# Attention layer with a shared expert and eight routed experts

A Trainium2 kernel in raw Bass, and a series of changes to it. Each change is traced through the code, then its result is given.

The kernel runs attention and routing batch by batch, scatters one payload row per token into the DRAM buffer `scr`, and then works through `NSLOT` = 23 slots of 128 rows, each belonging to one expert. Expert weights sit in a ring of three buffers, `exq["hi"]` and `exq["lo"]`: ACT and DVE fill it with experts 0 to 2, and `pool` overwrites it with experts 3 to 7. `tables` computes on DVE the running slot totals `cu`, each slot's expert `es` and its ring index. Two counting semaphores tie the engines together at run time: `s_exp` counts experts placed in the ring and is awaited by PE in `load`, while `s_slot` counts finished slots, after one first mark from a memset in `tables`, and is awaited by `pool` in `gate`. Other order comes from each engine's program order and from the token lists that each `Queue` entry carries.

## The inputs

The reference program's inputs, by name, type and shape:

~~~text
L0_attn_x: float32 [8, 256, 256]
L0_attn_w_down_q: float32 [192, 256]
L0_attn_b_down_q: float32 [192]
L0_attn_w_up_q: float32 [256, 192]
L0_attn_b_up_q: float32 [256]
L0_attn_w_down_kv: float32 [64, 256]
L0_attn_b_down_kv: float32 [64]
L0_attn_w_up_k: float32 [256, 64]
L0_attn_b_up_k: float32 [256]
L0_attn_w_up_v: float32 [256, 64]
L0_attn_b_up_v: float32 [256]
L0_attn_wq_r: float32 [256, 192]
L0_attn_bq_r: float32 [256]
L0_attn_wk_r: float32 [256, 64]
L0_attn_bk_r: float32 [256]
L0_attn_wo: float32 [256, 256]
L0_attn_bo: float32 [256]
L0_ffn_router_w: float32 [8, 256]
L0_ffn_gate_up_proj: float32 [8, 256, 1024]
L0_ffn_down_proj: float32 [8, 512, 256]
L0_ffn_shared_gate_w: float32 [256, 512]
L0_ffn_shared_up_w: float32 [256, 512]
L0_ffn_shared_down_w: float32 [512, 256]
~~~

## The kernel

This version passes the check below. Parts that the changes do not touch are left out, as marked.

~~~python
from contextlib import ExitStack
import numpy as np
import concourse.bass as bass
from concourse import mybir
ALU = mybir.AluOpType
ACT = mybir.ActivationFunctionType
AX = mybir.AxisListType.X
F32 = mybir.dt.float32
F32R = mybir.dt.float32r
BF16 = mybir.dt.bfloat16
F16 = mybir.dt.float16
I32 = mybir.dt.int32
U32 = mybir.dt.uint32
P = 128
B, S, D = 8, 256, 256
H, HD = 16, 16
DQ, DKV = 192, 64
T = B * S
E, FI = 8, 512
KT = D // P
FK = FI // P
NSLOT = T // P + E - 1
NRING = 3
EPS = 1e-5
THETA = 10000.0
UH = 8
UNITS = B * 2
NSTK = 3
KS = 3 * HD
VC = HD + 1
VW = 3 * VC
PVW = 2 * VC
ROW = 772
REG = T + P
C_H, C_X, C_Y, C_ID = 0, D, 2 * D, 3 * D
BIG = float(1 << 20)
W_COLS = {}
def _cols(table, names):
    at = 0
    for name, n in names:
        table[name] = (at, at + n)
        at += n
    return at
NW = _cols(W_COLS, [("dn0", 256), ("dn1", 256), ("tq", 128), ("tq2", 128), ("tk2", 128),
                    ("qa", 128), ("qa2", 128), ("ka2", 128), ("qb", 128), ("qb2", 128), ("kb2", 128),
                    ("v2", 256), ("wo0", 256), ("wo1", 256), ("r0", 8), ("r1", 8)])
NR = 6 * 128
R_AT = W_COLS["qa"][0]
G_COLS = {}
NG = _cols(G_COLS, [("g0", FI), ("g1", FI), ("u0", FI), ("u1", FI), ("d0", D), ("d1", D), ("d2", D), ("d3", D)])
K_COLS = {}
NK = _cols(K_COLS, [("tab", S), ("selq", P), ("selk", P), ("ident", P), ("lt", P), ("w8", E), ("ebase", E),
                    ("slot", NSLOT), ("row", NSLOT), ("tok", T // P)])
B_COLS = {n: i for i, n in enumerate(["ct0", "ct1", "qa", "ka", "qb", "kb", "rqa", "rka", "rqb", "rkb", "t"])}
def rope_tables():
    with np.errstate(over="ignore", divide="ignore"):
        exps = np.arange(0, D, 2, dtype=np.float32)
        tn = np.float32(1.0) / (np.float32(THETA) ** exps / np.float32(D))
        ang = np.outer(np.arange(S, dtype=np.float32), tn).astype(np.float32)
    cos, sin = np.cos(ang), np.sin(ang)
    turns = np.nonzero((cos != 1).any(0) | (sin != 0).any(0))[0]
    return cos, sin, 2 * (int(turns.max()) + 1)
NROT = rope_tables()[2]
PERM = [np.array([HD * (UH * half + h) + d for d in range(HD) for h in range(UH)]) for half in range(2)]
class Queue:
    def __init__(self, sem):
        self.sem, self.n, self.items = sem, 0, []
    def __call__(self, fn, *after):
        self.items.append((fn, after, None))
        self.n += 1
        return (self.sem, self.n)
    def dma(self, fn, slot, *after):
        self.items.append((fn, after, slot))
        slot.n += 16
        return (slot.sem, slot.n)
    def mark(self, fn, flag, *after):
        self.items.append((fn, after, flag))
        flag.n += 1
        return (flag.sem, flag.n)
    def raw(self, fn, *after):
        self.items.append((fn, after, False))
    def run(self, eng):
        seen = {}
        for fn, after, own in self.items:
# ... lines 85 to 89 left out
            ins = fn(eng)
            if own is None:
                ins.then_inc(self.sem, 1)
            elif own:
                ins.then_inc(own.sem, own.by)
class Slot:
    def __init__(self, sem, by=16):
        self.sem, self.by, self.n = sem, by, 0
class Ring:
    def __init__(self, bufs):
        self.bufs, self.idle = list(bufs), [(i, []) for i in range(len(bufs))]
    def ready(self):
        return bool(self.idle)
    def take(self):
        i, toks = self.idle.pop(0)
        return i, self.bufs[i], toks
    def give(self, i, *toks):
        self.idle.append((i, list(toks)))
def weave(gens):
    live = [[g, n, 0] for g, n in gens]
    while live:
        live.sort(key=lambda x: (x[2] + 0.5) / x[1])
        for x in live:
            try:
                blocked = next(x[0])
            except StopIteration:
                live.remove(x)
                break
            if not blocked:
                x[2] += 1
                break
        else:
            raise RuntimeError("no buffer for any part")
def build(nc, x, wts, bcol, brow, shw, gate_up, down, cst, out):
    with ExitStack() as top:
        top.enter_context(nc.allow_low_precision("operands are split into exact parts"))
        _build(nc, top, x, wts, bcol, brow, shw, gate_up, down, cst, out)
def _build(nc, top, x, wts, bcol, brow, shw, gate_up, down, cst, out):
    def sem(name):
        return top.enter_context(nc.semaphore(name))
    pe, act, dve, pool, sp = (Queue(sem(f"done_{n}")) for n in ("pe", "act", "dve", "pool", "sp"))
    slots = {}
    def slot(name):
        if name not in slots:
            slots[name] = Slot(sem("dma_" + name))
        return slots[name]
    def sb_in(ctx, side=None):
        return lambda name, shape, dt: ctx.enter_context(nc.sbuf_tensor(name, shape, dt, side=side))
    psum = [top.enter_context(nc.psum_tensor(f"bank{i}", [P, 512], F32)) for i in range(8)]
    scr = nc.dram_tensor("scr", [E * REG, ROW], F32, kind="Internal").ap()
    keep = sb_in(top)
    kc = keep("kc", [P, NK], F32)
    small = keep("small", [P, 2560], F32)
    small_at = [0]
    ohb = [keep(f"ohb{i}", [P, 2, E], BF16) for i in range(2)]
    ht_y = keep("ht_y", [P, 2, D], F32)
    one_buf = keep("one_buf", [P, 1], F32)
    gate_buf = keep("gate_buf", [P, E], F32)
    zero = keep("zero", [P, ROW], F32)
    tab_buf = keep("tab_buf", [P, 3, NSLOT, E], F32)
    def tiny(n):
        a = small_at[0]
        small_at[0] += n
        assert small_at[0] <= 2560
        return small[:, a:a + n]
    def k(name, r0=0, r1=P):
        a, b = K_COLS[name]
        return kc[r0:r1, a:b]
    def mm(o, l, r, start, stop, *after):
        return pe(lambda e: e.matmul(o, l, r, start=start, stop=stop), *after)
    def mms(o, pairs, *after):
        for i, (l, r) in enumerate(pairs):
            t = mm(o, l, r, i == 0, i == len(pairs) - 1, *(after if i == 0 else ()))
        return t
    def tr(o, i, *after):
        n = i.shape[0]
        return pe(lambda e: e.transpose(o, i, k("ident", 0, n)[:, 0:n]), *after)
    def a_copy(o, i, *after):
        return act(lambda e: e.activation(o, i, ACT.Copy), *after)
    def a_bias(o, i, b, *after):
        return act(lambda e: e.activation(o, i, ACT.Identity, bias=b), *after)
    def a_affine(o, i, b, s, *after):
        return act(lambda e: e.activation(o, i, ACT.Identity, bias=b, scale=s), *after)
    def tt(q, o, a, b, op, *after):
        return q(lambda e: e.tensor_tensor(o, a, b, op), *after)
    def ts(q, o, a, s1, s2, op0, op1, *after):
        if op1 is None:
            return q(lambda e: e.tensor_scalar(o, a, s1, None, op0), *after)
        return q(lambda e: e.tensor_scalar(o, a, s1, s2, op0, op1), *after)
    def stt(q, o, a, s, b, op0, op1, *after):
        return q(lambda e: e.scalar_tensor_tensor(out=o, in0=a, scalar=s, in1=b, op0=op0, op1=op1), *after)
    def red(o, i, op, *after):
        return dve(lambda e: e.tensor_reduce(o, i, AX, op), *after)
    def cp(q, o, i, *after):
        return q(lambda e: e.tensor_copy(o, i), *after)
    def rsqrt(v, n, t0):
        a, y, u = tiny(n), tiny(n), tiny(n)
        t = ts(dve, a, v, EPS, None, ALU.add, None, t0)
        yield
        t = ts(dve, u.bitcast(I32), a.bitcast(I32), 1, None, ALU.logical_shift_right, None, t)
        yield
        t = ts(dve, y.bitcast(I32), u.bitcast(I32), -1, 0x5F3759DF, ALU.mult, ALU.add, t)
        yield
        for _ in range(3):
            t = stt(dve, u, y, -0.5, y, ALU.mult, ALU.mult, t)
            yield
            t = tt(dve, u, u, a, ALU.mult, t)
            yield
            t = stt(dve, y, u, 1.5, y, ALU.add, ALU.mult, t)
            yield
        return y, t
    def stats(rows, t0):
        mv = tiny(4).rearrange("p (t c) -> p t c", t=2)
        for i in range(2):
            bn = tiny(6)
            t = dve(lambda e, bn=bn, i=i: e.bn_stats(bn, rows[i]), t0)
            yield
            t = dve(lambda e, bn=bn, i=i: e.bn_aggr(mv[:, i, :], bn), t)
            yield
        rs, t = yield from rsqrt(mv[:, :, 1], 2, t)
        return mv, rs, t
# ... lines 211 to 229 left out
    NP_ = 4
# ... lines 231 to 256 left out
    def w(name, parts, r=P):
        a, b = W_COLS[name]
        return parts[0:r, a:b]
    def g(name, parts, m=None):
        a, b = G_COLS[name]
        if m is not None:
            a, b = a + P * m, a + P * (m + 1)
        return parts[:, a:b]
# ... lines 265 to 272 left out
    def load_x(b):
        t_x[b] = sp.dma(lambda e: e.dma_start(xr[b % 2][:, :, :], xv[b]), slot(f"x{b % 2}"), x_free[b % 2])
# ... lines 275 to 294 left out
    for i in range(2):
        t = pool(lambda e, i=i: e.memset(vv[i][:, :, :, :], 0.0), t_eb)
        t_vz.append(pool(lambda e, i=i: e.memset(vv[i][:, :, :, HD:HD + 1], 1.0), t))
    t_lt = cp(pool, ltb[:, :], k("lt"), t_k)
    t_1b = pool(lambda e: e.memset(oneb[:, :], 1.0))
    brw = avg[0][0:64, :, :, :].rearrange("p t h d -> p (t h d)")
    t = act(lambda e: e.activation(rowb[0:1, :], brw[0:1, :], ACT.Copy), t_rb, t_rz)
    t = act(lambda e: e.activation(rowb[32:33, :], brw[32:33, :], ACT.Copy), t)
    t_rowb = tt(dve, rowb[32:33, :], brw[32:33, :], rowb[32:33, :], ALU.subtract, t)
    t = tt(dve, bq[:, :], bc[:, B_COLS["qa"]:B_COLS["qa"] + 4], bc[:, B_COLS["rqa"]:B_COLS["rqa"] + 4], ALU.add, t_b)
    t_bq = t
    t_wsplit = []
    for i, (a, b) in enumerate(w_parts):
        t0 = [t_w[i]]
        if i == 1:
            t0 = [tt(dve, stage[:, a:b], stage[:, a:b], stage[:, NW:NW + NR], ALU.add, t_w[i], t_wr)]
        t1 = act(lambda e, a=a, b=b: e.activation(wh[:, a:b], stage[:, a:b], ACT.Copy), *t0)
        t2 = tt(dve, wl[:, a:b], stage[:, a:b], wh[:, a:b], ALU.subtract, t1)
        t_wsplit.append(t2)
    t_wdn, t_wup, t_wvo = t_wsplit
    def shared_weights():
        t0 = sp.dma(lambda e: e.dma_start(stage[:, 0:NG], shw), slot("sw"), t_wdn, t_wup, t_wvo)
        step = NG // 6
        for a in range(0, NG, step):
            t1 = ts(pool, sgh[:, a:a + step], stage[:, a:a + step], 1.0, None, ALU.mult, None, t0)
            t2 = tt(pool, sgl[:, a:a + step], stage[:, a:a + step], sgh[:, a:a + step], ALU.subtract, t1)
            yield
        done["sw"] = t2
        done["zero"] = t2 = pool(lambda e: e.memset(zero[:, :], 0.0), t2)
        for i in range(2):
            t2 = pool(lambda e, i=i: e.memset(pay[i][:, :, C_ID:ROW], 0.0), t2)
        done["payz"] = t2
    def bank(ring):
        while not ring.ready():
            yield True
        return ring.take()
    hs = {}
    def proj1(b):
        xb = xr[b % 2]
        mv, rs, t = yield from stats([xb[:, i, :] for i in range(2)], t_x[b])
        for i in range(2):
            t_h = ts(dve, xb[:, i, :], xb[:, i, :], mv[:, i, 0:1], rs[:, i:i + 1], ALU.subtract, ALU.mult, t)
        yield
        i_, bk, fr = yield from bank(gb)
# ... lines 339 to 365 left out
        yield
        t2 = stt(dve, c0l[:, :], p0, b0, c0h[:, :], ALU.add, ALU.subtract, t1, free)
        t2 = stt(dve, q2[64:128, :], p1[0:64, :], b1[0:64, :], q2[0:64, :], ALU.add, ALU.subtract, t1, free)
        t2 = stt(dve, kv2[64:128, :], p1[64:128, :], b1[64:128, :], kv2[0:64, :], ALU.add, ALU.subtract, t1, free)
        gb.give(i_, t2)
        done["ct", b] = [t1, t2]
    def q_pairs(b, n):
        c0h, c0l, q2, _ = ct[b % 2]
        return [(w(n, wh), c0h[:, :]), (w(n, wl), c0h[:, :]), (w(n, wh), c0l[:, :]),
                (w(n + "2", wh), q2[:, :]), (w(n + "2", wl, 64), q2[0:64, :])]
    def k_pairs(b, n):
        kv2 = ct[b % 2][3]
        return [(w(n + "2", wh), kv2[:, :]), (w(n + "2", wl, 64), kv2[0:64, :])]
    stk_free = {}
    def up(b, half, rot):
# ... lines 381 to 391 left out
        for i in range(2):
            bi = bq[:, 2 * half + i:2 * half + i + 1]
            t2 = stt(dve, qkl[half][:, i, :], bk[:, i * S:(i + 1) * S], bi, qkh[half][:, i, :], ALU.add, ALU.subtract,
                     t1, free)
        gb.give(i_, t2)
# ... lines 397 to 409 left out
    def proj2(b):
        i_, bk, fr = yield from bank(gb)
        t = mms(bk[:, 0:S], q_pairs(b, "tq") + k_pairs(b, "tk"), done["ct", b], t_wdn, fr)
        yield
        bi = bc[:, B_COLS["t"]:B_COLS["t"] + 1]
        rot = stt(dve, um[:, :], bk[:, 0:S], bi, k("tab"), ALU.add, ALU.mult, t, done.get("um_free", []), t_k)
        gb.give(i_, rot)
        yield
        yield from up(b, 0, rot)
# ... lines 419 to 440 left out
    def scores(u):
# ... lines 442 to 455 left out
        free = done.get(("nmp_free", u % 2), [])
        t1 = ts(dve, nm[:, 0:16], mxf, -1.0, None, ALU.mult, None, t, free)
        yield
        t1 = stt(dve, nm[:, 16:32], mxf, -1.0, nm[:, 0:16], ALU.mult, ALU.subtract, t1)
# ... lines 460 to 469 left out
    def attend(u):
# ... lines 471 to 476 left out
        def pv():
# ... lines 478 to 492 left out
            if h % 4 == 3:
                isn, buf, fs = yield from bank(sums)
                sm, rc = buf[:, 0:8 * VC].rearrange("p (g c) -> p g c", c=VC), buf[:, 8 * VC:8 * VC + 8]
                t = red(sm, bk[:, 0:8 * PVW].rearrange("p (g s c) -> p g c s", g=8, s=2), ALU.add, t, fs)
                pv_banks.give(i_, t)
                yield
# ... lines 499 to 533 left out
    def project(b):
# ... lines 535 to 567 left out
        yield
        t2 = tt(dve, xs, ht_y[:, :, :], xs, ALU.add, t1, t_xr)
        done["y_free"] = [t2]
        yield
        mv, rs, t = yield from stats([pb[:, i, C_X:C_X + D] for i in range(2)], t2)
        for i in range(2):
            t1 = ts(dve, h2[:, i, :], pb[:, i, C_X:C_X + D], mv[:, i, 0:1], rs[:, i:i + 1], ALU.subtract, ALU.mult,
                    t, done.get("h2_free", []))
        done["h2", b] = [t1]
        yield
    def route(b):
# ... lines 579 to 600 left out
        lg = tiny(2 * E)
        t = cp(dve, lg, bk[:, 0:2 * E], t)
        gb.give(i_, t)
        yield
# ... lines 605 to 615 left out
        t = red(m2, key, ALU.max, t)
        te = ts(dve, ex, ex, 1.0, None, ALU.add, None, te)
        yield
        oh = tiny(2 * E).rearrange("p (t e) -> p t e", t=2)
# ... lines 620 to 622 left out
        ob = ohb[b % 2]
        t = cp(dve, ob[:, :, :], oh, t, done.get(("oh_free", b % 2), []))
        for i in range(2):
            th = ts(pool, pb[:, i, C_H:C_H + D], h2[:, i, :], sc[:, i:i + 1], None, ALU.mult, None, te,
                    pay_free.get(b - 2, []))
        for i in range(2):
            th = cp(pool, pb[:, i, C_ID:C_ID + 1], k("tok")[:, 2 * b + i:2 * b + i + 1], done["payz"],
                    pay_free.get(b - 2, []))
        done["h2_free"] = [th]
# ... lines 632 to 641 left out
        t1 = tt(dve, v, bk[:, 0:2 * E].rearrange("p (t e) -> p t e", t=2),
                cnt[b - 1].unsqueeze(1).broadcast_to([P, 2, E]), ALU.add, t, t_cnt[b - 1])
        t2 = tt(dve, c2, bk[:, 2 * E:3 * E], cnt[b - 1], ALU.add, t, t_cnt[b - 1])
        gb.give(i_, t2)
        cnt[b], t_cnt[b] = c2, t2
# ... lines 647 to 649 left out
        df, di = tiny(2), tiny(2).bitcast(U32)
        t1 = red(df, v, ALU.add, t1)
        yield
        dest[b] = di, cp(dve, di, df, t1)
    def shared(b):
        hh, hl = h2th[b % 2], h2tl[b % 2]
        free = done.get("ac_free", [])
        for m in range(FK):
# ... lines 658 to 665 left out
            t = act(lambda e, th=th, bk=bk: e.activation(th, bk[:, 0:S], ACT.Tanh, scale=0.5), t,
                    done.get(("th_free", m % 2), []))
            t = stt(dve, th, th, 1.0, bk[:, 0:S], ALU.add, ALU.mult, t)
            yield
            t = stt(dve, th, th, 0.5, bk[:, S:2 * S], ALU.mult, ALU.mult, t)
# ... lines 671 to 679 left out
            t = mms(bk[:, i * D:(i + 1) * D],
                    [(l[:, m, c], g(f"d{m}", q)) for m in range(FK) for l, q in ((ach, sgh), (ach, sgl), (acl, sgh))],
                    t1, t2, fr)
            yield
        done["ac_free"] = [t]
        pb = pay[b % 2]
        t = a_copy(pb[:, :, C_Y:C_Y + D], bk[:, :].rearrange("p (t d) -> p t d", t=2), t, pay_free.get(b - 2, []))
        gb.give(i_, t)
        di, td = dest[b]
        yield
        toks = []
        for i in range(2):
            toks.append(pool.dma(lambda e, i=i: e.indirect_dma_start(
                scr, bass.IndirectOffsetOnAxis(di[:, i:i + 1], 0), pb[:, i, :], None),
                slot(f"sc{b % 2}{i}"), t, td, done["pay", b]))
        pay_free[b] = toks
    exq = {}
    s_exp = Slot(sem("experts_ready"), 1)
    s_slot = Slot(sem("slots_done"), 1)
    PIECES = 3
    wv = [gate_up[e].rearrange("(k p) n -> p k n", p=P) for e in range(E)]
    dv = [down[e].rearrange("(k p) n -> p k n", p=P) for e in range(E)]
    def load_expert(e_, j, *after):
        src = dv[e_] if j == 2 else wv[e_][:, j, :]
        dst = exq["stg"][:, j, :]
        if j == 2:
            dst = dst.rearrange("p (k n) -> p k n", k=FK)
        return sp.dma(lambda e: e.dma_start(dst, src), slot(f"ex{j}"), *after)
    def first_experts(free):
        for e_ in range(NRING):
            t_l = [load_expert(e_, j, free, exq.get(("raw", j), [])) for j in range(PIECES)]
            yield
            for j in range(PIECES):
                for c in range(0, 1024, 512):
                    a = 1024 * j + c
                    raw, hi, lo = exq["stg"][:, j, c:c + 512], exq["hi"][:, e_, a:a + 512], exq["lo"][:, e_, a:a + 512]
                    t1 = a_copy(hi, raw, t_l[j], free)
                    last = j == PIECES - 1 and c == 512
                    fn = lambda e, lo=lo, raw=raw, hi=hi: e.tensor_tensor(lo, raw, hi, ALU.subtract)
                    t2 = dve.mark(fn, s_exp, t1, free) if last else dve(fn, t1, free)
                    yield
                exq["raw", j] = [t2]
    tab = {}
    def tables():
        bc8 = lambda a: a.unsqueeze(1).broadcast_to([P, NSLOT, E])
        ns, cf = tiny(E), tiny(E)
        ci = tiny(E).bitcast(I32)
        cum = [tiny(E + 4) for _ in range(4)]
        dve.mark(lambda e: e.memset(one_buf[:, :], 1.0), s_slot)
        t = None
        for a in cum:
            t = dve(lambda e, a=a: e.memset(a, 0.0))
        t = tt(dve, ns, cnt[B - 1], k("ebase"), ALU.subtract, t_cnt[B - 1], t)
        yield
        t = ts(dve, ci, ns, float(P - 1), None, ALU.add, None, t)
        yield
        t = ts(dve, ci, ci, 7, None, ALU.logical_shift_right, None, t)
        yield
        t = cp(dve, cum[0][:, 4:4 + E], ci, t)
        yield
        for i, sh in enumerate((1, 2, 4)):
            t = tt(dve, cum[i + 1][:, 4:4 + E], cum[i][:, 4:4 + E], cum[i][:, 4 - sh:4 - sh + E], ALU.add, t)
            yield
        cu = cum[3][:, 4:4 + E]
        cx = cum[3][:, 3:3 + E]
        tail = tiny(E).bitcast(I32)
        done["tail"] = tail, cp(dve, tail, cnt[B - 1], t)
        ge, gx, pr = (tab_buf[:, i, :, :] for i in range(3))
        slot8 = k("slot").unsqueeze(2).broadcast_to([P, NSLOT, E])
        t1 = tt(dve, ge, slot8, bc8(cu), ALU.is_ge, t)
        t = tt(dve, gx, slot8, bc8(cx), ALU.is_ge, t)
        yield
        es, cxs, nss, r, inv, st = (tiny(NSLOT) for _ in range(6))
        t1 = red(es, ge[:, :, 0:E - 1], ALU.add, t1)
        t = tt(dve, gx[:, :, 0:E - 1], gx[:, :, 0:E - 1], ge[:, :, 0:E - 1], ALU.subtract, t, t1)
        yield
        t2 = tt(dve, pr, gx, bc8(cx), ALU.mult, t)
        yield
        t2 = red(cxs, pr, ALU.add, t2)
        t3 = tt(dve, gx, gx, bc8(ns), ALU.mult, t2)
        yield
        t2 = stt(dve, r, cxs, float(-P), k("row"), ALU.mult, ALU.add, t2)
        t3 = red(nss, gx, ALU.add, t3)
        yield
        t3 = tt(dve, inv, r, nss, ALU.is_ge, t2, t3)
        t2 = stt(dve, st, es, float(REG), r, ALU.mult, ALU.add, t1, t2)
        yield
        start = tiny(NSLOT).bitcast(I32)
        tab["start"] = start
        tab["t_start"] = ts(dve, start, st, cnt[B - 1][:, E - 1:E], None, ALU.min, None, t2)
        tab["inv"], tab["t_inv"] = inv, t3
        yield
        m3, ring, need, ends = (tiny(NSLOT).bitcast(I32) for _ in range(4))
        f3, f6 = tiny(NSLOT), tiny(NSLOT)
        t = ts(dve, f3, es, float(NRING), float(NRING), ALU.is_ge, ALU.mult, t1)
        t4 = ts(dve, f6, es, float(2 * NRING), float(NRING), ALU.is_ge, ALU.mult, t1)
        yield
        t = tt(dve, f3, f3, f6, ALU.add, t, t4)
        t5 = cp(dve, need, es, t1)
        t6 = cp(dve, ends[:, 0:E], cu, t1)
        yield
        t = tt(dve, ring, es, f3, ALU.subtract, t)
        tab["ring"], tab["need"], tab["ends"] = ring, need, ends
        tab["t_regs"] = [t, t5, t6]
    def routed():
        gt, hT, hTl, aT, aTl, th = (slotb[n] for n in ("gt", "hT", "hTl", "aT", "aTl", "th"))
        banks = [r.idle.pop(0)[1] if False else None for r in ()]
        t_hT, t_act, t_aT, t_y = {}, {}, {}, {}
        gu_free = {0: bank_free[0] + bank_free[1], 1: bank_free[2] + bank_free[3]}
        t_free, a_free = bank_free[4], bank_free[5]
        d_free = {0: bank_free[6], 1: bank_free[7]}
        hT_free, aT_free, th_free = {0: [], 1: []}, {0: [], 1: []}, {0: [], 1: []}
        def turn(s):
            nonlocal t_free
            bk = psum[4]
            for kk in range(KT):
                t = tr(bk[:, kk * P:(kk + 1) * P], gt[:, s, C_H + kk * P:C_H + (kk + 1) * P], t_row[s], t_free)
            bv = bk[:, 0:D].rearrange("p (k t) -> p k t", k=KT)
            t1 = a_copy(hT[s % 2][:, :, :], bv, t, hT_free[s % 2], late_done)
            t2 = tt(dve, hTl[s % 2][:, :, :], bv, hT[s % 2][:, :, :], ALU.subtract, t1, hT_free[s % 2], late_done)
            t_free = [t2]
            t_hT[s] = [t1, t2]
        regs = {}
        def gate_up_(s):
            def load(e):
                need = e.value_load(tab["need"][0:1, s:s + 1], min_val=0, max_val=E - 1)
                regs[s] = e.value_load(tab["ring"][0:1, s:s + 1], min_val=0, max_val=NRING - 1)
                e.wait_ge(s_exp.sem, need + 1)
            pe.raw(load, tab["t_regs"])
            for j in range(2):
                bk = psum[2 * (s % 2) + j]
                n = 0
                for kk in range(KT):
                    for l, q in ((hT, "hi"), (hT, "lo"), (hTl, "hi")):
                        def fn(e, l=l, q=q, kk=kk, j=j, bk=bk, n=n):
                            r = exq[q][:, bass.ds(regs[s], 1), 1024 * kk + 512 * j:1024 * kk + 512 * j + 512]
                            return e.matmul(bk[:, :], l[s % 2][:, kk, :], r.rearrange("p a n -> p (a n)"),
                                            start=n == 0, stop=n == 5)
                        t = pe(fn, t_hT[s], gu_free[s % 2])
                        n += 1
                tab["gu", s, j] = t
            hT_free[s % 2] = [t]
        def silu(s):
            o = th[s % 2][:, :]
            pg, pu = psum[2 * (s % 2)], psum[2 * (s % 2) + 1]
            t = act(lambda e: e.activation(o, pg[:, :], ACT.Tanh, scale=0.5), tab["gu", s, 0], th_free[s % 2],
                    late_done)
            t = stt(dve, o, o, 1.0, pg[:, :], ALU.add, ALU.mult, t)
            t = stt(dve, o, o, 0.5, pu[:, :], ALU.mult, ALU.mult, t, tab["gu", s, 1])
            gu_free[s % 2] = [t]
            t_act[s] = t
        def turn_act(s):
            nonlocal a_free
            bk = psum[5]
            for m in range(FK):
                t = tr(bk[:, m * P:(m + 1) * P], th[s % 2][:, m * P:(m + 1) * P], t_act[s], a_free)
            th_free[s % 2] = [t]
            bv = bk[:, :].rearrange("p (k t) -> p k t", k=FK)
            t1 = a_copy(aT[s % 2][:, :, :], bv, t, aT_free[s % 2], late_done)
            t2 = tt(dve, aTl[s % 2][:, :, :], bv, aT[s % 2][:, :, :], ALU.subtract, t1, aT_free[s % 2], late_done)
            a_free = [t2]
            t_aT[s] = [t1, t2]
        def down_(s):
            bk = psum[6 + s % 2]
            n = 0
            for m in range(FK):
                for l, q in ((aT, "hi"), (aT, "lo"), (aTl, "hi")):
                    def fn(e, l=l, q=q, m=m, n=n):
                        r = exq[q][:, bass.ds(regs[s], 1), 2048 + D * m:2048 + D * (m + 1)]
                        return e.matmul(bk[:, 0:D], l[s % 2][:, m, :], r.rearrange("p a n -> p (a n)"),
                                        start=n == 0, stop=n == 3 * FK - 1)
                    last = n == 3 * FK - 1
                    t = pe.mark(fn, s_slot) if last else pe(fn, t_aT[s], d_free[s % 2])
                    n += 1
            aT_free[s % 2] = [t]
            y = gt[:, s, C_Y:C_Y + D]
            t = tt(dve, y, bk[:, 0:D], y, ALU.add, t, t_row[s])
            d_free[s % 2] = [t]
            t_y[s] = t
        def finish(group):
            n = len(group)
            mv = tiny(2 * n).rearrange("p (t c) -> p t c", t=n)
            t = None
            for i, s in enumerate(group):
                bn = tiny(6)
# ... lines 865 to 873 left out
            for i, s in enumerate(group):
                xs, y = gt[:, s, C_X:C_X + D], gt[:, s, C_Y:C_Y + D]
                t1 = act(lambda e, xs=xs, i=i: e.activation(xs, xs, ACT.Identity, bias=nm[:, i:i + 1]), t, t_row[s])
                t2 = stt(dve, xs, y, rs[:, i:i + 1], xs, ALU.mult, ALU.add, t1)
                t3 = stt(dve, oi[:, i:i + 1], tab["inv"][:, s:s + 1], BIG, gt[:, s, C_ID:C_ID + 1], ALU.mult, ALU.add,
                         tab["t_inv"], t_row[s])
                ends[s] = (oi[:, i:i + 1], [t2, t3])
                yield
        ends = {}
        tab["out"] = ends
        groups = [list(range(a, min(a + 4, NSLOT))) for a in range(0, NSLOT, 4)]
        fins = []
        def step_fin(n):
            for _ in range(n):
                while fins:
                    try:
                        next(fins[0])
                        break
                    except StopIteration:
                        fins.pop(0)
        turn(0)
        for i in range(NSLOT + 2):
            if i < NSLOT:
                gate_up_(i)
            if i + 1 < NSLOT:
                turn(i + 1)
            step_fin(1)
            if i < NSLOT:
                silu(i)
            step_fin(2)
            if 0 <= i - 1 < NSLOT:
                turn_act(i - 1)
            step_fin(2)
# ... lines 907 to 950 left out
                gens.append((project(b - 1), 40))
            if 0 <= b - 2 < B:
                sh[b - 2] = shared(b - 2)
                gens.append((part(sh[b - 2], 8), 8))
        weave(gens)
    early.close()
    sb = sb_in(top)
    exq["stg"] = sb("stg", [P, PIECES, 1024], F32)
    exq["hi"] = sb("exh", [P, NRING, 3072], F32R)
    exq["lo"] = sb("exl", [P, NRING, 3072], F32R)
    early_done = [(q.sem, q.n) for q in (pe, act, dve, pool)] + [t for u in range(UNITS - NSTK, UNITS)
                                                                for t in done["stk", u] + done["nm", u]]
    fe = first_experts(early_done)
    sh[6] = shared(6)
    weave([(project(7), 40), (part(sh[6], 8), 8), (part(fe, 10), 10)])
    weave([(route(7), 18), (sh[6], 8), (part(fe, 10), 10)])
    sh[7] = shared(7)
    weave([(sh[7], 16), (tables(), 14), (fe, 10)])
    late.close()
    sb = sb_in(top, "right")
    slotb = {"gt": sb("gt", [P, NSLOT, ROW], F32)}
    for name, shape, dt in (("hT", [P, KT, P], F32R), ("hTl", [P, KT, P], F32R), ("aT", [P, FK, P], F32R),
                            ("aTl", [P, FK, P], F32R), ("th", [P, FI], F32)):
        slotb[name] = [sb(f"{name}{i}", shape, dt) for i in range(2)]
    late_done = [(q.sem, q.n) for q in (pe, act, dve, pool)] + pay_free[6] + pay_free[7]
    bank_free = {}
    for ring, base in ((s_banks, 0), (st_banks, 2), (pv_banks, 4), (gb, 5)):
        for i, toks in ring.idle:
            bank_free[base + i] = toks
    t_tail = []
    tail, td = done["tail"]
    for e_ in range(E):
        def fn(e, e_=e_):
            at = e.value_load(tail[0:1, e_:e_ + 1], min_val=REG * e_, max_val=REG * e_ + T)
            return e.dma_start(scr[bass.ds(at, P), :], zero[:, :])
        t_tail.append(sp.dma(fn, slot(f"tail{e_}"), td, done["zero"]))
    t_row = {}
    for s in range(NSLOT):
        def fn(e, s=s):
            at = e.value_load(tab["start"][0:1, s:s + 1], min_val=0, max_val=E * REG - P)
            return e.dma_start(slotb["gt"][:, s, :], scr[bass.ds(at, P), :])
        t_row[s] = sp.dma(fn, slot(f"row{s}"), tab["t_start"], late_done, t_tail,
                          *[t for v in pay_free.values() for t in v])
    t_gate = []
    raw_free = {j: exq["raw", j] for j in range(PIECES)}
    for e_ in range(NRING, E):
        t_l = [load_expert(e_, j, raw_free[j]) for j in range(PIECES)]
        def gate(e, e_=e_):
            v = e.value_load(tab["ends"][0:1, e_ - NRING:e_ - NRING + 1], min_val=0, max_val=NSLOT)
            e.wait_ge(s_slot.sem, v + 1)
        pool.raw(gate, tab["t_regs"])
        t_gate = tt(pool, gate_buf[:, :], k("w8"), k("w8"), ALU.mult, t_gate)
        for j in range(PIECES):
            a = 1024 * j
            raw, hi, lo = (q[:, i, c:c + 1024] for q, i, c in
                           ((exq["stg"], j, 0), (exq["hi"], e_ % NRING, a), (exq["lo"], e_ % NRING, a)))
            t1 = ts(pool, hi, raw, 1.0, None, ALU.mult, None, t_l[j])
            fn = lambda e, lo=lo, raw=raw, hi=hi: e.tensor_tensor(lo, raw, hi, ALU.subtract)
            t2 = pool.mark(fn, s_exp, t1) if j == PIECES - 1 else pool(fn, t1)
            raw_free[j] = [t2]
    routed()
    outv = out.rearrange("b s d -> (b s) d")
    t_out = []
    for s in range(NSLOT):
        oi, toks = tab["out"][s]
        t_out.append(pool.dma(lambda e, s=s, oi=oi: e.indirect_dma_start(
            outv, bass.IndirectOffsetOnAxis(oi, 0), slotb["gt"][:, s, C_X:C_X + D], None,
            bounds_check=T - 1, oob_is_err=False), slot(f"out{s}"), toks))
    block = top.enter_context(nc.Block())
    @block.sync
    def _(e):
        sp.run(e)
        for sem_, v in t_out:
            e.wait_ge(sem_, v)
    @block.gpsimd
    def _(e):
        pool.run(e)
    @block.scalar
    def _(e):
        act.run(e)
    @block.vector
    def _(e):
        dve.run(e)
    @block.tensor
    def _(e):
        pe.run(e)
def _rows(a):
    return [a[i:i + P] for i in range(0, a.shape[0], P)]
def _twice(a):
    return np.concatenate([a, a], 0)
def layout(x):
    f = np.float32
    cos, sin, nrot = rope_tables()
    wq, wkv = x["L0_attn_w_down_q"], x["L0_attn_w_down_kv"]
    dn = np.concatenate([wq, wkv], 0).T
    uq, uk, rq, rk = (x[f"L0_attn_{n}"].T for n in ("w_up_q", "w_up_k", "wq_r", "wk_r"))
    part = np.arange(nrot) ^ 1
    def turned(a, at):
        o = np.zeros((a.shape[0], P), f)
        o[:, at:at + nrot] = a[:, :nrot]
        o[:, at + 32:at + 32 + nrot] = a[:, part]
        return o
    def still(a):
        o = a.copy()
        o[..., :nrot] = 0
        return o
# ... lines 1057 to 1093 left out
    def put(n, v):
        c[:, K_COLS[n][0]:K_COLS[n][1]] = v
    put("ident", np.eye(P, dtype=f))
    put("lt", (p[:, None] < p[None, :]).astype(f))
    put("w8", np.arange(E, 0, -1, dtype=f))
    put("ebase", REG * np.arange(E, dtype=f))
    put("slot", np.arange(NSLOT, dtype=f))
    put("row", P * np.arange(NSLOT, dtype=f)[None, :] + p[:, None])
    put("tok", P * np.arange(T // P, dtype=f)[None, :] + p[:, None])
    return dict(x=x["L0_attn_x"].reshape(T, D), wts=wts, bcol=bcol, brow=brow, shw=shw,
                gate_up=x["L0_ffn_gate_up_proj"], down=x["L0_ffn_down_proj"], cst=c)
def kernel(**inputs):
    import concourse.bacc as bacc
    from concourse.bass_utils import run_bass_kernel_spmd
    arrays = {n: np.ascontiguousarray(a) for n, a in layout({n: np.asarray(v) for n, v in inputs.items()}).items()}
    nc = bacc.Bacc("TRN2", target_bir_lowering=False, num_devices=1)
    args = [nc.dram_tensor("in_" + n, a.shape, mybir.dt.from_np(a.dtype), kind="ExternalInput").ap()
            for n, a in arrays.items()]
    out = nc.dram_tensor("out_0", (B, S, D), F32, kind="ExternalOutput").ap()
    build(nc, *args, out)
    r = run_bass_kernel_spmd(nc, [{"in_" + n: a for n, a in arrays.items()}], core_ids=[0])
    return r.results[0]["out_0"]
~~~

## The check

Each version is built for the chip and then run in the instruction-level simulator with its race detector on. The run must end, and the outputs must be finite and agree with the reference within bounds. A version can fail by a data race (a PSUM bank conflict among them), a semaphore race, a deadlock, NaN or inf, wrong values, a read of memory that it has not written, or a refusal by the build. The simulator fills memory that was never written with NaN and refuses most reads of bytes that still belong to an earlier tile.

## Change 1, to the kernel above

~~~diff
--- before.py
+++ after.py
@@ -775,8 +775,8 @@
         t4 = ts(dve, f6, es, float(2 * NRING), float(NRING), ALU.is_ge, ALU.mult, t1)
         yield
         t = tt(dve, f3, f3, f6, ALU.add, t, t4)
-        t5 = cp(dve, need, es, t1)
-        t6 = cp(dve, ends[:, 0:E], cu, t1)
+        t5 = ts(dve, need, es, 1.0, None, ALU.add, None, t1)
+        t6 = ts(dve, ends[:, 0:E], cu, 1.0, None, ALU.add, None, t1)
         yield
         t = tt(dve, ring, es, f3, ALU.subtract, t)
         tab["ring"], tab["need"], tab["ends"] = ring, need, ends
@@ -802,9 +802,9 @@
         regs = {}
         def gate_up_(s):
             def load(e):
-                need = e.value_load(tab["need"][0:1, s:s + 1], min_val=0, max_val=E - 1)
+                need = e.value_load(tab["need"][0:1, s:s + 1], min_val=1, max_val=E)
                 regs[s] = e.value_load(tab["ring"][0:1, s:s + 1], min_val=0, max_val=NRING - 1)
-                e.wait_ge(s_exp.sem, need + 1)
+                e.wait_ge(s_exp.sem, need)
             pe.raw(load, tab["t_regs"])
             for j in range(2):
                 bk = psum[2 * (s % 2) + j]
@@ -996,8 +996,8 @@
     for e_ in range(NRING, E):
         t_l = [load_expert(e_, j, raw_free[j]) for j in range(PIECES)]
         def gate(e, e_=e_):
-            v = e.value_load(tab["ends"][0:1, e_ - NRING:e_ - NRING + 1], min_val=0, max_val=NSLOT)
-            e.wait_ge(s_slot.sem, v + 1)
+            v = e.value_load(tab["ends"][0:1, e_ - NRING:e_ - NRING + 1], min_val=1, max_val=NSLOT + 1)
+            e.wait_ge(s_slot.sem, v)
         pool.raw(gate, tab["t_regs"])
         t_gate = tt(pool, gate_buf[:, :], k("w8"), k("w8"), ALU.mult, t_gate)
         for j in range(PIECES):
~~~

The change adds one to `need` and `ends` when `tables` writes them, and `load` and `gate` wait for the loaded value itself, with bounds raised by one. Two things are to be checked: whether `need` holds the `s_exp` count at which the slot's expert is in the ring, and whether `ends` holds the `s_slot` count at which the overwritten expert's last slot is finished.

`es` adds the seven comparisons in `ge[:, :, 0:E - 1]`, so it is the slot's expert index, 0 to 7, and `need` becomes 1 to 8, inside `min_val=1, max_val=E`. Each expert's final `lo` write marks `s_exp` once: `dve.mark` for experts 0 to 2, `pool.mark` for 3 to 7. The load of expert 3's third piece takes `raw_free[2]`, the token of the third mark, so pool's marks come after DVE's. Expert e is therefore ready at count e + 1, which is `need`.

On `s_slot` the memset of `one_buf` counts 1, and the last matmul of `down_(s)` brings s + 2. An expert's last slot is `cu - 1`, finished at `cu + 1`, the number now stored in `ends`. The Trainium skill's TensorE page states that matmuls complete in program order, so that mark covers all earlier ring reads. `gate` loads entries 0 to 4; 2048 tokens on five experts fill at most 16 + 4 = 20 slots, so the values lie within 1 and 24.

Verdict: it passes the check.

Result: the version passed the check.

## Change 2, on top of change 1

~~~diff
--- before.py
+++ after.py
@@ -143,7 +143,6 @@
     small_at = [0]
     ohb = [keep(f"ohb{i}", [P, 2, E], BF16) for i in range(2)]
     ht_y = keep("ht_y", [P, 2, D], F32)
-    one_buf = keep("one_buf", [P, 1], F32)
     gate_buf = keep("gate_buf", [P, E], F32)
     zero = keep("zero", [P, ROW], F32)
     tab_buf = keep("tab_buf", [P, 3, NSLOT, E], F32)
@@ -725,7 +724,6 @@
         ns, cf = tiny(E), tiny(E)
         ci = tiny(E).bitcast(I32)
         cum = [tiny(E + 4) for _ in range(4)]
-        dve.mark(lambda e: e.memset(one_buf[:, :], 1.0), s_slot)
         t = None
         for a in cum:
             t = dve(lambda e, a=a: e.memset(a, 0.0))
@@ -776,7 +774,7 @@
         yield
         t = tt(dve, f3, f3, f6, ALU.add, t, t4)
         t5 = ts(dve, need, es, 1.0, None, ALU.add, None, t1)
-        t6 = ts(dve, ends[:, 0:E], cu, 1.0, None, ALU.add, None, t1)
+        t6 = cp(dve, ends[:, 0:E], cu, t1)
         yield
         t = tt(dve, ring, es, f3, ALU.subtract, t)
         tab["ring"], tab["need"], tab["ends"] = ring, need, ends
@@ -996,7 +994,7 @@
     for e_ in range(NRING, E):
         t_l = [load_expert(e_, j, raw_free[j]) for j in range(PIECES)]
         def gate(e, e_=e_):
-            v = e.value_load(tab["ends"][0:1, e_ - NRING:e_ - NRING + 1], min_val=1, max_val=NSLOT + 1)
+            v = e.value_load(tab["ends"][0:1, e_ - NRING:e_ - NRING + 1], min_val=0, max_val=NSLOT)
             e.wait_ge(s_slot.sem, v)
         pool.raw(gate, tab["t_regs"])
         t_gate = tt(pool, gate_buf[:, :], k("w8"), k("w8"), ALU.mult, t_gate)
~~~

The change removes `one_buf` and its memset's mark on `s_slot`, stores `cu` unchanged in `ends`, and loads it in `gate` with bounds 0 to `NSLOT`. Two things are to be checked: whether `s_slot` reaches the count in `ends` exactly when `down_` has finished the old expert's last slot, and whether no other wait relies on the removed mark or memset.

With the memset gone, `s_slot` rises by `pe.mark(fn, s_slot)`, on the last matmul of each `down_` call, so slot s brings it to s + 1. An expert's last slot is `cu - 1`, which finishes at count `cu`. `t6` copies that number and `gate` waits for it. The Trainium skill's TensorE page has matmuls completing in program order, so earlier slots' ring reads are done as well. Entry 0 is 0 only for an expert without slots, and entry 4 is at most 16 + 4 = 20, so bounds 0 and 23 hold.

The removed `dve.mark` line assigned its token to nothing, and `mark` raises `flag.n` but not the queue's own `n`, so the DVE counts in other tokens are unchanged. `down_` does use the flag's count: its last `t` is a token on `s_slot`, awaited by the addition into `y`. `flag.n` is counted as the program is built, so that token becomes s + 1 together with the semaphore.

Verdict: it passes the check.

Result: the version passed the check.

## Change 3, on top of change 1

~~~diff
--- before.py
+++ after.py
@@ -996,7 +996,7 @@
     for e_ in range(NRING, E):
         t_l = [load_expert(e_, j, raw_free[j]) for j in range(PIECES)]
         def gate(e, e_=e_):
-            v = e.value_load(tab["ends"][0:1, e_ - NRING:e_ - NRING + 1], min_val=1, max_val=NSLOT + 1)
+            v = e.value_load(tab["ends"][0:1, e_ - NRING:e_ - NRING + 1], min_val=0, max_val=NSLOT)
             e.wait_ge(s_slot.sem, v)
         pool.raw(gate, tab["t_regs"])
         t_gate = tt(pool, gate_buf[:, :], k("w8"), k("w8"), ALU.mult, t_gate)
~~~

The change sets the bounds of the `value_load` in `gate` to 0 and `NSLOT`, and leaves `ends` and the wait as they are. Two things are to be checked: whether every entry of `ends` that `gate` loads lies within 0 and `NSLOT`, and whether the loaded value is the `s_slot` count at which the ring buffer's old expert has been fully read.

In the version it starts from, `t6` stores `cu` plus 1 in eight entries of `ends`. `gate` loads entry `e_ - NRING`, and `e_` runs from 3 to 7, so it reads entries 0 to 4. Entry 4 covers the slots of five experts. With 2048 tokens in all, the five terms, each (ns + 127) >> 7, add up to at most 16 + 4 = 20. The loaded values therefore lie between 1 and 21, inside 0 and `NSLOT` = 23. Only entry 7 could come to 24, and it is not loaded.

`s_slot` takes one increment from the memset of `one_buf` and one from the last matmul of each `down_(s)`, which brings it to s + 2. The old expert's last slot is `cu - 1`, so it is finished at `cu + 1`, the loaded value. The Trainium skill's TensorE page states that matmuls complete in program order, so by that count the expert's `gate_up_` and `down_` reads of the ring have all ended. Pool's overwrite stands behind this wait.

Verdict: it passes the check.

Result: the version passed the check.

## Change 4, on top of change 1

~~~diff
--- before.py
+++ after.py
@@ -776,7 +776,7 @@
         yield
         t = tt(dve, f3, f3, f6, ALU.add, t, t4)
         t5 = ts(dve, need, es, 1.0, None, ALU.add, None, t1)
-        t6 = ts(dve, ends[:, 0:E], cu, 1.0, None, ALU.add, None, t1)
+        t6 = cp(dve, ends[:, 0:E], cu, t1)
         yield
         t = tt(dve, ring, es, f3, ALU.subtract, t)
         tab["ring"], tab["need"], tab["ends"] = ring, need, ends
~~~

The change writes `cu` itself into `ends`, while `gate` keeps its bounds of 1 to `NSLOT + 1` and its wait for the loaded value. Two things are to be checked: whether each entry of `ends` that `gate` loads is at least 1, and whether `s_slot` reaches it only after `down_` has finished the last slot reading the overwritten parts of `exq["hi"]` and `exq["lo"]`.

`gate` loads entries 0 to 4 of `ends`, which now hold the running totals `cu` of experts 0 to 4. Running totals do not fall, so all five are at least 1 once expert 0 owns a token; an empty expert 0 would put a 0 under `min_val=1`.

The first increment of `s_slot` is the memset of `one_buf`; each `down_` adds one more. A wait for `cu` is thus met after `cu - 1` slots, and slot `cu - 1`, the old expert's last, is not covered. If expert 0 has a single slot, the memset alone opens the gate for expert 3. Pool then runs `ts(pool, hi, raw, 1.0, None, ALU.mult, None, t_l[j])` into ring buffer 0, columns 0 to 1023 of `exq["hi"]`. Its token is a DMA that waited on `raw_free[j]`, a DVE token, and that stands in `sp` behind row loads whose `late_done` was taken before `routed()`, so nothing orders it after `gate_up_(0)`, whose `hT` and `hTl` matmuls read columns 0 to 511 there. With more slots, `down_(cu - 1)` is left unordered against the third piece. Either way pool can overwrite weights still being read.

Verdict: it fails with a data race.

Result: the version failed with a data race.

~~~text
RaceCondition: Single-core race (core 0)
WRITE(exh) without proper synchronization with prior op READ(exh) which is PE instruction #3317, but this WRITE is only synchronized with PE instructions through #3312.
Prior Instruction I-9274 :  PE Matmult out=[dt.float32@bank0_set:[[512, 128], [1, 512]]] in=[dt.float32r@exh_set:R[PE_tmp_9268][[9216, 128], [1, 512]], dt.float32r@hTl0_set:[[256, 128], [1, 128]]] start_tensor_calc=False stop_tensor_calc=False tile_size=(128, 128) tile_position=(0, 0)  update:S[done_pe]++1
[cut]
~~~

## Change 5, to the kernel above

~~~diff
--- before.py
+++ after.py
@@ -996,8 +996,8 @@
     for e_ in range(NRING, E):
         t_l = [load_expert(e_, j, raw_free[j]) for j in range(PIECES)]
         def gate(e, e_=e_):
-            v = e.value_load(tab["ends"][0:1, e_ - NRING:e_ - NRING + 1], min_val=0, max_val=NSLOT)
-            e.wait_ge(s_slot.sem, v + 1)
+            v = e.value_load(tab["ends"][0:1, e_ - NRING:e_ - NRING + 1], min_val=1, max_val=NSLOT + 1)
+            e.wait_ge(s_slot.sem, v)
         pool.raw(gate, tab["t_regs"])
         t_gate = tt(pool, gate_buf[:, :], k("w8"), k("w8"), ALU.mult, t_gate)
         for j in range(PIECES):
~~~

The change makes `gate` wait on `s_slot` for the loaded value rather than that value plus one, and moves the load's bounds to 1 and `NSLOT + 1`. Two things are to be checked: whether that wait holds `pool` until `down_` has finished the last slot of the expert being overwritten in the ring, and whether every entry of `ends` loaded there lies within the bounds.

`tables` still marks `s_slot` once with the memset of `one_buf`, and `down_(s)` marks it once per slot, so slot s is finished at count s + 2. `ends` holds plain `cu`, and the old expert's last slot is `cu - 1`, finished at `cu + 1`. The wait for `v` ends one slot early. For expert 3 the entry is expert 0's; if that expert fills one slot, `v` is 1 and the memset alone satisfies it.

Pool then writes `hi` of piece 0, columns 0 to 1023 of ring buffer 0. The write also awaits `t_l[0]`, a DMA that waits on DVE's `raw_free[0]` and stands in `sp` behind row loads whose `late_done` was taken before `routed()`. No token links it to PE's `gate_up_(0)`, which reads columns 0 to 511 of that buffer in `exq["hi"]`. With several slots the unordered reader is `down_(cu - 1)`, against piece 2.

Entries 0 to 4 are at most 16 + 4 = 20, under 24, and reach 1 when expert 0 owns a token. The bounds therefore do not stop an early value, and the overwrite races with PE's reads.

Verdict: it fails with a data race.

Result: the version failed with a data race.

~~~text
RaceCondition: Single-core race (core 0)
WRITE(exh) without proper synchronization with prior op READ(exh) which is PE instruction #3317, but this WRITE is only synchronized with PE instructions through #3312.
Prior Instruction I-9276 :  PE Matmult out=[dt.float32@bank0_set:[[512, 128], [1, 512]]] in=[dt.float32r@exh_set:R[PE_tmp_9270][[9216, 128], [1, 512]], dt.float32r@hTl0_set:[[256, 128], [1, 128]]] start_tensor_calc=False stop_tensor_calc=False tile_size=(128, 128) tile_position=(0, 0)  update:S[done_pe]++1
[cut]
~~~
